# A change to a kernel

A Trainium2 kernel in raw Bass. Each change is traced through the code before it is run; then its result is given, and at the end why.

## The inputs

From the reference program:

~~~python
kernel_name = 'mk_gnn_ffn_d1_gnn_r8_21ac81'
~~~

The reference program's inputs, by name, type and shape:

~~~text
x: float32 [6250, 256]
src: int32 [206250]
dst: int32 [206250]
L0_gnn_W1: float32 [256, 256]
L0_gnn_b1: float32 [256]
L0_gnn_W2: float32 [256, 256]
L0_gnn_b2: float32 [256]
L0_ffn_Wr: float32 [256, 8]
L0_ffn_br: float32 [8]
L0_ffn_ln_g: float32 [8, 256]
L0_ffn_ln_b: float32 [8, 256]
L0_ffn_W1: float32 [8, 256, 1024]
L0_ffn_b1: float32 [8, 1024]
L0_ffn_W2: float32 [8, 1024, 256]
L0_ffn_b2: float32 [8, 256]
~~~

## The kernel

This version passes the check below. Parts that the changes do not touch are left out, as marked.

~~~python
import math
from contextlib import ExitStack
import concourse.bass as bass
from concourse import mybir
P = 128
D = 256
KF = D // P
NODES = 6250
BLOCKS = -(-NODES // P)
PAD_NODES = BLOCKS * P
ROWS = PAD_NODES + P
EDGES = 206250
EDGE_TILES = -(-EDGES // P)
WIN = 8
WINS = PAD_NODES // WIN
# ... lines 16 to 32 left out
fp16 = mybir.dt.float16
bf16 = mybir.dt.bfloat16
i32 = mybir.dt.int32
u16 = mybir.dt.uint16
ALU = mybir.AluOpType
ACT = mybir.ActivationFunctionType
AX = mybir.AxisListType
GRP = 13
GROUPS = EDGE_TILES // GRP
DIFFS = 6
HRING = 4
HTURNS = GROUPS // HRING
BANK = 512
RING = 4
U = 7
TURNS = BLOCKS // U
R = BLOCKS
LANES = 7
G = 3
ADJ_TURNS = BLOCKS
ADJ_ITEMS = ADJ_TURNS * R
BANKS = 4
COUNT_SCALE = 0.25
STEP = 2
BANK_ITEMS = 5
SPAN = BANK_ITEMS * STEP
BANKS_ALL = NODES // SPAN
COLS = -(-BANKS_ALL // P)
COL_ITEMS = BANK_ITEMS * P
ALL_ITEMS = COLS * COL_ITEMS
CELLS2 = STEP * BLOCKS
CHUNK = 4 * P
FOLDS = ((0, 2), (2, 4), (4, 5))
LANE_BANKS = 3
RING_BANKS = 4 * LANE_BANKS
SLOTS_R = RING_BANKS * BANK_ITEMS
SEEK_V = 3
FINE_V = 2
X_LOADS = 7
PAD_DST = 1 << 14
DENSE = 40
TAKEN = BLOCKS - DENSE
TAKE_MOST = 35
# ... lines 76 to 81 stand in the diff
TAKE_FROM, TAKE_END = 40, 505
TAKE_AT = [TAKE_FROM + i * (TAKE_END - TAKE_FROM) // len(TAKES) for i in range(len(TAKES))]
BANKS_D = DENSE * P // SPAN
COLS_D = BANKS_D // P
LAST = [(P * (b + 1) - 1) // SPAN for b in range(DENSE)]
FIRST_AT, FIRST_PARTS = 14, 6
assert FIRST_AT > LAST[0] + 1 and FIRST_AT + FIRST_PARTS < LAST[1] + BANKS
LAG_SUM, SUM_PARTS = 2, 10
LAG_COMBINE, LAG_HIGH, LAG_LOW = 12, 15, 28
X_EACH, X_RING = BLOCKS // X_LOADS, 2
XW_FIRST, XW_EACH = 17, 4
XW_LAST = XW_FIRST + (COLS - 1) * XW_EACH
LATE = BLOCKS - XW_LAST
LOW_LATER = 2
COL_BLOCKS = P * SPAN // P
PARTS = 5
ROW = D + EXPERTS
W_COLS = KF * HIDDEN
HELD = 4
W_EVERY = 3
TOP_ENDS = (8, 16, 24, 32, 40, 44, 49)
TOP_MOST = max(e - a for a, e in zip((0,) + TOP_ENDS, TOP_ENDS))
TOP_VALUE = 2048
VALUES = -(-PAD_NODES // TOP_VALUE)
LIST_RING = 4
ACT_VALUES, ACT_VALUES_LAST = 6, 4
M = 4
PAIR_TURNS = PAIRS // M
UNIT_COLS = PAIRS + -(-SINGLES // M) * M + 2
assert SINGLES >= EXPERTS and 2 * M < SINGLES + 1 and SINGLES <= 2 * M + 1
POOL_HOLDS = 3 * M + 3
assert NODES % SPAN == 0 and BLOCKS % X_LOADS == 0 and P % STEP == 0 and COLS + 2 <= X_LOADS
assert KF * HIDDEN == HB * D and TOP_ENDS[-1] == BLOCKS and VALUES * TOKEN_TILES <= BANK
assert W_EVERY * (2 * EXPERTS - 1) + 1 < BLOCKS
assert GROUPS * GRP == EDGE_TILES and HTURNS * HRING == GROUPS and TURNS * U == BLOCKS
assert R % LANES == 0 and G < BANKS and ITEMS <= ADJ_ITEMS and ADJ_ITEMS <= ITEM_COLS * P and PAIR_TURNS * M == PAIRS
PLAN_PARTS, PLAN = [], 0
for _places in (range(0, 17), range(17, 33), range(33, R)):
    _last = [min(_g + G, len(_places)) - 1 for _g in range(0, len(_places), G)]
    PLAN_PARTS.append((PLAN, _places, [_places[_j] for _j in _last]))
    PLAN += len(_places) + len(_last)
class Kernel:
    def __init__(self, nc, ctx, dram):
        self.nc, self.ctx, self.io = nc, ctx, dram
        self.top = (nc.sbuf_usable_end - BLOCKS * 2 * D * 2) // 64 * 64
    def sb(self, name, shape, dt):
        return self.ctx.enter_context(self.nc.sbuf_tensor(name, shape, dt))
    def dr(self, name, shape, dt):
        return self.nc.dram_tensor(name, shape, dt, kind="Internal").ap()
def local(nc, st, tag=""):
    def banks(name, shape, dt):
        n = -(-shape[1] // BANK) * BANK
        return st.enter_context(nc.psum_tensor(name + tag, [P, n], dt))[0:shape[0], 0:shape[1]]
# ... lines 135 to 142 left out
    return lambda name, shape, dt: st.enter_context(nc.sbuf_tensor(name + tag, shape, dt)), banks, sem
# ... lines 144 to 153 left out
def build_constants(k):
# ... lines 155 to 187 left out
    k.adj_in = [k.nc.alloc_semaphore(f"adj_in{q}") for q in range(ADJ_RING)]
    k.oh_at = (k.top - SLOTS_R * (P + CELLS2) * 2) // 64 * 64
    k.ring_at = (k.top - ADJ_RING * ADJ_HALF * P * 2) // 64 * 64
    k.adj_ring = nc.alloc_sbuf_tensor_at("adj_ring", [P, ADJ_RING, ADJ_HALF * P], fp16, offset=k.ring_at)
# ... lines 192 to 197 left out
ROW_ORDER = [r for n in range(BLOCKS) for r in rows_at(n)]
# ... lines 199 to 202 left out
ENDED = sorted(range(BLOCKS), key=lambda b: (DONE[b], b < DENSE))
PLACE = {b: i for i, b in enumerate(ENDED)}
def load_adj(k, eng, m):
    b, a = m // 2, m % 2 * ADJ_HALF
    n = min(ADJ_HALF, BLOCKS - a)
    eng.dma_start(k.adj_ring[:, m % ADJ_RING, 0:n * P], k.adj[b][:, a * P:(a + n) * P]).then_inc(k.adj_in[m % ADJ_RING], 16)
class Order:
    def __init__(self, taken):
        self.dense = DENSE if taken else BLOCKS
        self.slots = PARTS * self.dense
        done = {b: PARTS * b + PARTS - 1 for b in range(self.dense)}
        self.takes = {}
        begin = PARTS
        for g in range(BLOCKS - self.dense):
            end = PARTS * (1 + (g + 1) * (self.dense - 3) // TAKEN) + 1
            items = [i for i, (t, j) in enumerate(TAKES) if t == g]
            for i in items:
                self.takes[i] = begin + (i - items[0]) * (end + 1 - begin) // len(items)
            begin, done[self.dense + g] = end + 1, self.takes[items[-1]]
# ... lines 222 to 255 left out
def build_layer_one(k, gst):
# ... lines 257 to 259 left out
    k.rows = [own("rows0", [P, BLOCKS, 2 * D], fp16), nc.alloc_sbuf_tensor_at("rows1", [P, BLOCKS, 2 * D], fp16, offset=k.top)]
    xs = k.rows[1][:].bitcast(fp32)
    with ExitStack() as st:
        sb, pb, sem = local(nc, st)
        pool_of = k.rows[0][:].bitcast(i32).rearrange("p b d -> p (b d)")
# ... lines 265 to 321 left out
        code = spare[:, ALL_ITEMS:3 * ALL_ITEMS].bitcast(fp32).rearrange("p (c j e) -> p c j e", c=COLS, j=BANK_ITEMS)
        spare = spare[:, 3 * ALL_ITEMS:]
        to_lane = spare[:, 0:SPAN * P].rearrange("p (r n) -> p r n", r=SPAN)
        spare = spare[:, SPAN * P:]
        in_block = spare[:, 0:SPAN * COL_BLOCKS].rearrange("p (r b) -> p r b", r=SPAN)
        spare = spare[:, SPAN * COL_BLOCKS:]
        spread = spare[:, 0:SPAN * COLS * COL_BLOCKS].rearrange("p (r c b) -> p r c b", r=SPAN, c=COLS)
        below = oh_cell[:].rearrange("p r c -> p (r c)")[:, SLOTS_R * CELLS2 - ALL_ITEMS:]
        x_odd_at = k.oh_at + -(-2 * (2 * EDGE_TILES + 2 * COL_ITEMS) // 64) * 64
        x_odd = nc.alloc_sbuf_tensor_at("m_x_odd", [P, X_EACH, D], fp32, offset=x_odd_at)
        assert x_odd_at + X_EACH * D * 4 <= k.oh_at + 2 * (SLOTS_R * (P + CELLS2) - ALL_ITEMS)
        spare = oh_lane[:].rearrange("p r v -> p (r v)")
        junk_v, junk_a = (spare[:, n * EDGE_TILES:(n + 1) * EDGE_TILES].bitcast(bf16) for n in range(2))
        edges_h = spare[:, 2 * EDGE_TILES:2 * EDGE_TILES + 2 * COL_ITEMS].bitcast(i32).rearrange("p (j e) -> p j e", j=BANK_ITEMS)
        w = sb("m_w", [P, KF, D], fp32)
        brow = sb("m_b1", [P, D], fp32)
        x_even = sb("m_x_even", [P, TAKE_RING, D], fp32)
        x_bufs = (x_even, x_odd)
        act_in = sb("m_act_in", [P, 3, D], fp32)
        take_oh = sb("m_take_oh", [P, TAKE_HOTS * TAKE_GROUP, P], fp16)
        took = x_even[:].bitcast(fp16)
        assert nc.sbuf_base <= k.oh_at, nc.sbuf_base - k.oh_at
        ps = st.enter_context(nc.psum_tensor("mp", [P, BANKS * BANK], fp32))
        ps_o = [pb(f"mp_o{q}", [P, 2 * D], fp32) for q in range(2)]
        ps_x = [pb(f"mp_x{q}", [P, 2 * D], fp32) for q in range(2)]
        io_done, ones_done, signed_ready, below_ready, le_ready = (sem("m_" + x) for x in ("io", "ones", "signed", "below", "le_n"))
        (ids, step, heads_in, w_in, b_in, signs, tiles_ready, fine, first_ready, lanes_ready, codes_ready, t_done,
         t_copied, deg_ready, turn_ready, deg_t_done, rooted, dinv_ready, long_ready, long_done, fits_ready,
         var_ready, std_done, norm_ready, hi_done, lo_done) = (sem("m_" + x) for x in (
             "ids", "step", "heads_in", "w_in", "b_in", "signs", "tiles", "fine", "first", "lanes", "codes", "t_done",
             "t_copied", "deg", "turn", "deg_t", "rooted", "dinv", "long", "long_done", "fits", "var", "std",
             "norm", "hi", "lo"))
        (cells_ready, lane_ready, cell_ready, bank_done, emptied, looped, summed, half, agg_ready, act_ready,
         hi2_done, lo2_done, w_summed, w_ready, xw_done, xw_ready) = (sem("m_" + x) for x in (
             "cells", "lane_oh", "cell_oh", "bank", "emptied", "looped", "summed", "half", "agg", "act", "hi2", "lo2",
             "w_summed", "w_ready", "xw", "xw_ready"))
        valued, starts_sum, starts_ready, taken_in, take_ready, take_hot, take_used, rows0_out = (sem("m_" + x) for x in (
            "valued", "starts_sum", "starts", "taken_in", "take", "take_hot", "take_used", "rows0_out"))
        took_in = [sem(f"m_took{r}") for r in range(TAKE_RING)]
        xt_in = [sem(f"m_xt_in{g}") for g in range(X_LOADS)]
        x_in = [sem(f"m_x_in{g}") for g in range(X_LOADS)]
        chunk_in = [sem(f"m_chunk{c}") for c in range(COLS)]
# ... lines 364 to 369 stand in the diff
        def bank(n):
            return ps[:, (n % BANKS) * BANK:(n % BANKS + 1) * BANK]
        def slot(n):
            return n % RING_BANKS * BANK_ITEMS
        def ps_late(b):
            return (ps_x[0], ps_x[1], ps_o[1])[(b - XW_LAST) % 3][:, 0:D]
        def dst_blocks(n):
            return sorted({n * SPAN // P, (n * SPAN + SPAN - 1) // P})
        def turned(b):
            g, o = b // X_EACH, b % X_EACH * P
            return xs[:, g * X_EACH:(g + 1) * X_EACH, :].rearrange("p b d -> p (b d)").rearrange(
                "p (c n) -> p c n", c=KF)[:, :, o:o + P]
        def halves(ap):
            return ap.rearrange("p (c n) -> p c n", c=KF)
        def xw_between(c):
            return range(XW_FIRST + (c - 1) * XW_EACH, XW_FIRST + c * XW_EACH)
        def at_lag(n, lag):
            return [b for b in ENDED if DONE[b] + lag == n]
        def copies(c):
            return 2 * len(FOLDS) * (c + 1) if c < COLS_D else 2 * len(FOLDS) * COLS_D + len(FOLDS)
        def ps_sum(b):
            return ps_o[b % 2] if b < DENSE else ps_x[(b - DENSE) % 2]
        STEPS = max(DONE) + LAG_LOW + 1
        @block.sync
        def _(sp):
            with nc.allow_non_contiguous_dma(reason="the first edge of each tile"):
                sp.dma_start(heads, k.io["heads"][None, :].to_broadcast([P, EDGE_TILES])).then_inc(heads_in, 16)
            sp.dma_start(w[:], k.io["L0_gnn_W1"].rearrange("(c p) n -> p c n", p=P)).then_inc(w_in, 16)
            def load_turned(g):
                o, n = g * X_EACH * P, X_EACH * P
                sp.dma_start(xs[:, g * X_EACH:(g + 1) * X_EACH, :].rearrange("p b d -> p (b d)").rearrange("p (c n) -> p c n", c=KF),
                             k.io["x_turned"][:, o:o + n].rearrange("(c p) n -> p c n", p=P)).then_inc(xt_in[g], 16)
            def load_x(g):
                n = X_EACH
                if g >= X_RING:
                    sp.wait_ge(norm_ready, (g - X_RING + 1) * X_EACH)
                sp.dma_start(x_bufs[g % X_RING][:, 0:n, :],
                             k.io["x"][g * n * P:(g + 1) * n * P, :].rearrange("(b p) d -> p b d", p=P)).then_inc(x_in[g], 16)
            load_turned(0)
            load_x(0)
            load_turned(1)
            load_x(1)
# ... lines 412 to 431 left out
            def together():
                def store_rows(g):
                    n = BLOCKS // X_LOADS
                    sp.wait_ge(lo_done, last_row(g) + 1)
                    sp.dma_start(k.rows_d[0][g * n * P:(g + 1) * n * P, :].rearrange("(b p) d -> p b d", p=P),
                                 k.rows[0][:, g * n:(g + 1) * n, :]).then_inc(rows0_out, 16)
# ... lines 438 to 452 left out
                for n in range(STEPS):
# ... lines 454 to 456 left out
                    if n == BANKS_D:
                        sp.wait_ge(bank_done, BANKS_D)
# ... lines 459 to 462 left out
                    for b in at_lag(n, LAG_LOW):
                        sp.wait_ge(lo2_done, PLACE[b] + 1)
                        sp.dma_start(k.rows_d[1][b * P:(b + 1) * P, :], k.rows[1][:, b, :]).then_inc(k.rows1_out, 16)
# ... lines 466 to 471 left out
        def _(pool):
# ... lines 473 to 501 left out
            def loop(b):
                pool.wait_ge(emptied, LAST[b] + 1)
# ... lines 504 to 510 left out
            def together():
                takes = iter(range(len(TAKES)))
                i = next(takes)
                for n in range(STEPS):
# ... lines 515 to 521 left out
                    while i is not None and n >= (TAKE_FROM - 12 if i < TAKE_RING else TAKE_AT[i - TAKE_RING]):
                        take(i)
                        i = next(takes, None)
# ... lines 525 to 527 left out
        def _(dve):
# ... lines 529 to 652 left out
            def lows(rows):
                for r in rows:
                    dve.wait_ge(hi_done, ROW_PLACE[r] + 1)
                    src = turned(r) if r < XW_LAST else halves(ps_late(r))
                    nc.vector.scalar_tensor_tensor(halves(k.rows[0][:, r, D:2 * D]), src, scale_in[:, r:r + 1],
                                                   halves(k.rows[0][:, r, 0:D]), ALU.mult, ALU.subtract).then_inc(lo_done, 1)
            def combine(b):
                i = PLACE[b]
                q = i % 3
                dve.wait_ge(summed, i + 1)
                if i >= 3:
                    dve.wait_ge(lo2_done, i - 2)
# ... lines 665 to 672 left out
            def low_half(b):
                i = PLACE[b]
                dve.wait_ge(hi2_done, i + 1)
                nc.vector.tensor_tensor(k.rows[1][:, b, D:2 * D], act_in[:, i % 3, :], k.rows[1][:, b, 0:D],
                                        ALU.subtract).then_inc(lo2_done, 1)
            def takes():
# ... lines 679 to 695 left out
            def together():
                dve.wait_ge(b_in, 16)
                for n in range(STEPS):
                    if n < BANKS_D:
                        if n % LANE_BANKS == 0:
                            m = min(LANE_BANKS, BANKS_D - n)
# ... lines 702 to 724 left out
                    if n == 4:
                        dve.wait_ge(taken_in, 16 * TAKEN)
                        takes()
# ... lines 728 to 738 left out
        def _(pe):
# ... lines 740 to 766 left out
            def weigh(*blocks):
                for b in blocks:
# ... lines 769 to 771 left out
                    for c in range(KF):
                        mm = nc.tensor.matmul(ps_o[b % 2][:, 0:D], turned(b)[:, c, :], w[:, c, :], start=c == 0, stop=c == KF - 1)
# ... lines 774 to 794 left out
            for r in range(SPAN):
                mm = nc.tensor.matmul(ps_o[0][:, 0:COLS * COL_BLOCKS], to_lane[:, r, :], spread[:, r].rearrange("p c b -> p (c b)"),
# ... lines 797 to 805 left out
            def sum_part(b, part, parts):
                q = b % 2
                order = [s for s in ROW_ORDER if s != b] + [b]
                if part == 0:
                    if b >= 2:
                        pe.wait_ge(agg_ready, PLACE[b - 2] + 1)
                    pe.wait_ge(emptied, LAST[b] + 1)
                if b == 0:
                    pe.wait_ge(lo_done, ROW_PLACE[order[(part + 1) * BLOCKS // parts - 1]] + 1 if part < parts - 1 else BLOCKS)
                for i in range(part * BLOCKS // parts, (part + 1) * BLOCKS // parts):
                    s = order[i]
                    if s == b:
                        pe.wait_ge(looped, b + 1)
                    mm = nc.tensor.matmul(ps_o[q], counts[:, q, s, :], k.rows[0][:, s, :], start=i == 0, stop=i == BLOCKS - 1)
                if part == parts - 1:
                    mm.then_inc(summed, 1)
            def take(i):
                g, j = TAKES[i]
                b, r, h = DENSE + g, i % TAKE_RING, i // TAKE_GROUP
                if j == 0 and g >= 2:
                    pe.wait_ge(agg_ready, PLACE[b - 2] + 1)
                if i % TAKE_GROUP == 0:
                    pe.wait_ge(take_hot, h + 1)
                pe.wait_ge(took_in[r], 16 * (i // TAKE_RING + 1))
                nc.tensor.matmul(ps_sum(b), take_oh[:, h % TAKE_HOTS * TAKE_GROUP + i % TAKE_GROUP, :], took[:, r, :], start=j == 0,
                                 stop=False).then_inc(take_used, 1)
                if i + 1 == len(TAKES) or TAKES[i + 1][0] > g:
                    nc.tensor.matmul(ps_sum(b), k.ident_h[:], k.rows[0][:, b, :], start=False, stop=True).then_inc(summed, 1)
            def together():
                pe.wait_ge(t_copied, copies(COLS - 1))
                for n in range(max(DONE) + 1):
                    if n < BANKS_D:
                        if n % LANE_BANKS == 0:
                            pe.wait_ge(lane_ready, n // LANE_BANKS + 1)
                            pe.wait_ge(cell_ready, n // LANE_BANKS + 1)
                        if n >= BANKS:
                            pe.wait_ge(emptied, n - BANKS + 1)
                        for i in range(BANK_ITEMS):
                            mm = nc.tensor.matmul(bank(n)[:, i * CELLS2:(i + 1) * CELLS2], oh_lane[:, slot(n) + i, :],
                                                  oh_cell[:, slot(n) + i, :], start=True, stop=True)
                        mm.then_inc(bank_done, 1)
                    if n < LATE:
                        weigh_late(XW_LAST + n)
                    if FIRST_AT <= n < FIRST_AT + FIRST_PARTS:
                        sum_part(0, n - FIRST_AT, FIRST_PARTS)
                    for i, at in enumerate(TAKE_AT):
                        if at == n:
                            take(i)
                    for b in range(1, DENSE):
# ... lines 855 to 860 stand in the diff
        def _(act):
            act.wait_ge(ones_done, 1)
            nc.scalar.activation(k.held_act[:], k.ones[:, 0:1], ACT.Sign)
            act.wait_ge(cells_ready, 1)
            act.wait_ge(heads_in, 16)
            for c in range(SEEK_V, COLS):
                if c > SEEK_V:
                    act.wait_ge(signs, c - SEEK_V)
                nc.scalar.activation(junk_a, heads, ACT.Sign, bias=aim_neg[:, c, 0:1],
                                     accum_out=cnt[:, c:c + 1]).then_inc(signs, 1)
            act.wait_ge(signs, COLS - SEEK_V)
            def refine(c):
                act.wait_ge(chunk_in[c], 16)
                for j in range(FINE_V, BANK_ITEMS):
                    o = (j - FINE_V) * CHUNK
                    if c:
                        act.wait_ge(fine, (BANK_ITEMS - FINE_V) * (c - 1) + j - FINE_V + 1)
                    nc.scalar.activation(junk_a[:, o:o + CHUNK], chunk[:, c, :], ACT.Sign, bias=aim_neg[:, c, j:j + 1],
                                         accum_out=over[:, c, j - FINE_V:j - FINE_V + 1]).then_inc(fine, 1)
            def keep(*blocks):
                for b in blocks:
                    act.wait_ge(xw_done, b + 1)
                    nc.scalar.activation(turned(b), halves(ps_o[b % 2][:, 0:D]), ACT.Copy).then_inc(xw_ready, 1)
            refine(0)
            refine(1)
            keep(0, 1)
            refine(2)
            keep(2, 3)
            refine(3)
            keep(4, 5)
            refine(4)
            keep(*range(6, XW_FIRST))
            for c in range(COLS):
                beside = list(xw_between(c + 1)) if c + 1 < COLS else []
                if c == 4:
                    act.wait_ge(io_done, 8)
                    act.wait_ge(first_ready, COLS)
                    for g in range(TAKEN):
                        a, o = divmod((DENSE + g) * P, P * SPAN)
                        part, j = o // SPAN, o % SPAN // STEP
                        nc.scalar.activation(start_val[:, g:g + 1], first[:, a, j:j + 1], ACT.Copy,
                                             scale=k.ident[:, part:part + 1]).then_inc(valued, 1)
# ... lines 903 to 921 left out
            nc.scalar.activation(root[:], ps_o[0][:, 0:BLOCKS], ACT.Sqrt, bias=k.ones[:, 0:1]).then_inc(rooted, 1)
            def empty(n):
                act.wait_ge(bank_done, n + 1)
                items = bank(n)[:, 0:BANK_ITEMS * CELLS2].rearrange("p (a h d) -> p h a d", a=BANK_ITEMS, d=STEP)
                first_dst = n * SPAN
                for b in dst_blocks(n):
                    q = b % 2
                    if b >= 2 and b * P >= first_dst:
                        act.wait_ge(stored[q], 16 * (b // 2))
                        act.wait_ge(summed, PLACE[b - 2] + 1)
# ... lines 932 to 935 left out
                last.then_inc(emptied, 1)
            def together():
                for n in range(STEPS):
                    if n < BANKS_D:
# ... lines 940 to 942 left out
                    for r in rows_at(n):
# ... lines 944 to 947 left out
                        nc.scalar.activation(halves(k.rows[0][:, r, 0:D]), turned(r) if r < XW_LAST else halves(ps_late(r)), ACT.Copy,
                                             scale=scale_in[:, r:r + 1]).then_inc(hi_done, 1)
                    for b in at_lag(n, LAG_HIGH):
                        act.wait_ge(act_ready, PLACE[b] + 1)
                        nc.scalar.activation(k.rows[1][:, b, 0:D], act_in[:, PLACE[b] % 3, :], ACT.Copy).then_inc(hi2_done, 1)
            act.wait_ge(fits_ready, 1)
            choose(k, nc.scalar, together)
def build_general_tables(k, gst):
# ... lines 956 to 963 left out
    with ExitStack() as st:
        sb, pb, sem = local(nc, st)
        spare = k.rows[0][:].bitcast(i32).rearrange("p b d -> p (b d)")
        dst = spare[:, 0:EDGE_TILES]
        part = spare[:, 1 * EDGE_TILES:1 * EDGE_TILES + EDGE_TILES]
# ... lines 969 to 1028 left out
        def _(dve):
            def apart():
# ... lines 1031 to 1036 left out
                link(nc.vector.tensor_single_scalar(part[:], dst[:], 7, ALU.arith_shift_right))
                link(nc.vector.tensor_copy(hi[:], part[:]))
                link(nc.vector.tensor_single_scalar(part[:], dst[:], P - 1, ALU.bitwise_and))
                nc.vector.tensor_scalar(minus_lo[:], part[:], -1.0, None, ALU.mult).then_inc(minus_ready, 1)
                link(nc.vector.tensor_copy(lo[:], part[:]))
# ... lines 1042 to 1143 left out
        def _(pool):
            def apart():
# ... lines 1146 to 1151 left out
                for c in range(ITEM_COLS):
                    if c >= 4:
                        pool.wait_ge(cell_ready, c - 3)
                    for rows, name in ((rows_s, "src"), (rows_d, "dst")):
                        pool.indirect_dma_start(
                            out=rows[:, c % 4, :], out_offset=None, in_=k.io[name].rearrange("(t e) -> t e", e=P),
# ... lines 1158 to 1160 left out
        def _(pe):
            def apart():
# ... lines 1163 to 1182 left out
                for c in range(ITEM_COLS):
                    for j, rows, ready in ((0, rows_l, lane_ready), (1, rows_c, cell_ready)):
# ... lines 1185 to 1187 left out
                        nc.tensor.transpose(ps_t[(2 * c + j) % 4][:], rows[:, c % 4, :], k.ident[:]).then_inc(t_done, 1)
            apart()
def build_general_rows(k):
    nc = k.nc
    xs = k.rows[1][:].bitcast(fp32)
    with ExitStack() as st:
# ... lines 1194 to 1205 left out
        def _(dve):
# ... lines 1207 to 1211 left out
            def apart():
# ... lines 1213 to 1218 left out
                for b in range(BLOCKS):
                    hi, lo = k.rows[0][:, b, 0:D], k.rows[0][:, b, D:2 * D]
# ... lines 1221 to 1231 left out
def build_general_adjacency(k):
    nc = k.nc
    with ExitStack() as st:
# ... lines 1235 to 1241 left out
        ps = st.enter_context(nc.psum_tensor("jp", [P, BANKS * BANK], fp32))
        (iota_done, cells_ready, lane_ready, cell_ready, item_done, emptied, zeroed, block_ready, zeros_set, looped, held) = (
            sem("j_" + x) for x in ("iota", "cells", "lane", "cell", "item", "emptied", "zeroed", "block", "zeros", "looped", "held"))
        stored = [sem(f"j_stored{q}") for q in range(2)]
        block = st.enter_context(nc.Block())
        def bank(j):
            return ps[:, (j % BANKS) * BANK:(j % BANKS) * BANK + CELLS]
# ... lines 1249 to 1286 left out
        def _(pe):
            regs = [nc.tensor.alloc_register(f"j_plan{m}") for m in range(max(len(b) + len(w) for _, b, w in PLAN_PARTS))]
            def items(i, q, uses, first):
                for base, places, waits in PLAN_PARTS:
                    n = len(places) + len(waits)
                    nc.tensor.load(regs[0:n], k.plan[0:1, bass.ds(i * PLAN + base, n)])
                    banks = [nc.tensor.snap(g, min_val=0, max_val=(BANKS - 1) * BANK) for g in regs[0:len(places)]]
                    begun = [nc.tensor.snap(g, min_val=1, max_val=WINS) for g in regs[len(places):n]]
                    for j, r in enumerate(places):
                        if r % LANES == 0:
                            pe.wait_ge(lane_ready, i * (R // LANES) + (r // LANES + 1))
                        if j % G == 0:
                            pe.wait_ge(zeroed, begun[j // G])
                        pe.wait_ge(cell_ready, i * R + r + 1)
                        nc.tensor.matmul(ps[:, bass.ds(banks[j], CELLS)], oh_lane[:, r, :], oh_cell[:, r, :],
# ... lines 1302 to 1306 left out
        def _(act):
            regs = [nc.scalar.alloc_register(f"j_end{m}") for m in range(BLOCK_WINS)]
            def empty(i, q, uses, first):
# ... lines 1310 to 1313 left out
                def zero(j):
                    act.wait_ge(emptied, i * BLOCK_WINS + (j + 1))
                    nc.scalar.activation(bank(j), zeros[:], ACT.Copy).then_inc(zeroed, 1)
                for j in range(BLOCK_WINS):
                    act.wait_ge(item_done, ends[j])
                    nc.scalar.activation(counts[:, q, :, j * WIN:(j + 1) * WIN],
                                         bank(j).rearrange("p (h d) -> p h d", d=WIN), ACT.Copy,
                                         scale=COUNT_SCALE).then_inc(emptied, 1)
# ... lines 1322 to 1325 left out
            def apart():
                act.wait_ge(zeros_set, 1)
                for j in range(BANKS):
                    nc.scalar.activation(bank(j), zeros[:], ACT.Copy).then_inc(zeroed, 1)
# ... lines 1330 to 1341 left out
def build_general_layer(k):
    nc = k.nc
    with ExitStack() as st:
# ... lines 1345 to 1353 left out
        ps_o = [pb(f"p_o{i}", [P, 2 * D], fp32) for i in range(2)]
# ... lines 1355 to 1358 left out
        adj_in = [sem(f"_adj_in{q}") for q in range(2)]
        block = st.enter_context(nc.Block())
        WEIGHTS = 32
        rows = k.rows[0]
        @block.sync
        def _(sp):
            def body():
                sp.dma_start(w[:], k.io["L0_gnn_W1"].rearrange("(c p) n -> p c n", p=P)).then_inc(w_in, 16)
                sp.dma_start(brow[:], k.io["L0_gnn_b1"][None, :].to_broadcast([P, D])).then_inc(w_in, 16)
                for b in range(BLOCKS):
# ... lines 1369 to 1371 left out
                    sp.dma_start(adj[:, q, :], k.adj[b]).then_inc(adj_in[q], 16)
            body()
        @block.tensor
        def _(pe):
            def sum_part(b, part):
                q = b % 2
                if part == 0:
                    pe.wait_ge(adj_in[q], 16 * (b // 2 + 1))
                    if b >= 2:
                        pe.wait_ge(agg_ready, b - 1)
                for s in range(part * BLOCKS // PARTS, (part + 1) * BLOCKS // PARTS):
                    mm = nc.tensor.matmul(ps_o[q], adj[:, q, s * P:(s + 1) * P], rows[:, s, :], start=s == 0,
                                          stop=s == BLOCKS - 1)
                if part == PARTS - 1:
# ... lines 1386 to 1400 left out
            def body():
                pe.wait_ge(w_in, WEIGHTS)
                for b in range(BLOCKS + 1):
                    for part in range(PARTS):
                        if b < BLOCKS:
                            sum_part(b, part)
                        if part == 1 and 1 <= b <= BLOCKS:
                            turn_over(b - 1)
                        if part == 2 and 1 <= b <= BLOCKS:
# ... lines 1410 to 1412 left out
        def _(act):
# ... lines 1414 to 1418 left out
            def body():
                for b in range(BLOCKS):
# ... lines 1421 to 1423 left out
                    nc.scalar.activation(k.rows[1][:, b, 0:D], pre[:, q, :], ACT.Copy).then_inc(hi_done, 1)
            body()
        @block.vector
        def _(dve):
            def combine(b):
# ... lines 1429 to 1433 left out
                nc.vector.tensor_scalar(agg[:, q, :], ps_o[q][:, 0:D], d, None, ALU.mult).then_inc(half, 1)
                dve.wait_ge(half, b + 1)
                nc.vector.scalar_tensor_tensor(agg[:, q, :], ps_o[q][:, D:2 * D], d, agg[:, q, :], ALU.mult,
                                               ALU.add).then_inc(agg_ready, 1)
            def body():
                dve.wait_ge(w_in, WEIGHTS)
                for b in range(BLOCKS):
# ... lines 1441 to 1448 left out
                    nc.vector.tensor_tensor(k.rows[1][:, b, D:2 * D], pre[:, q, :], k.rows[1][:, b, 0:D],
                                            ALU.subtract).then_inc(lo_done, 1)
            body()
def build_layer_two(k, order):
    nc = k.nc
    with ExitStack() as st:
# ... lines 1455 to 1464 left out
        adj = k.adj_ring
# ... lines 1466 to 1491 left out
        gate = sb("_gate", [P, 2, BLOCKS], fp32)
        dense = sb("_dense", [P, BLOCKS, EXPERTS], fp32)
        assert nc.sbuf_base <= k.ring_at, nc.sbuf_base - k.ring_at
        late_at = [-(-(k.w_back_at + HELD * 4 * W_COLS * 2 + EXPERTS * D * 4) // 64) * 64]
        def late(name, shape, dt):
            o = late_at[0]
            n = math.prod(shape[1:]) * (2 if dt in (fp16, bf16) else 4)
            late_at[0] = o + -(-n // 64) * 64
            assert late_at[0] <= k.top + BLOCKS * 2 * D * 2
            return nc.alloc_sbuf_tensor_at(name + k.tag, shape, dt, offset=o)
        ranks = late("o_inner", [P, BLOCKS, EXPERTS], fp32)
        tot = late("o_tot", [P, EXPERTS, BLOCKS], fp32)
        cum = late("o_cum", [P, EXPERTS, BLOCKS], fp32)
        going = late("o_going", [P, EXPERTS, BLOCKS], fp32)
        cnt = late("o_cnt", [P, EXPERTS], fp32)
        cnt_i = late("o_cnt_i", [P, EXPERTS], i32)
        tiles_i = late("o_tiles_i", [P, 2, EXPERTS], i32)
        tiles = late("o_tiles", [P, 2, EXPERTS], fp32)
        apart = late("o_apart", [P, 2, EXPERTS], fp32)
        ends = late("o_ends", [P, 2, EXPERTS], fp32)
        ends_at = late("o_ends_at", [P, EXPERTS], fp32)
        begin = late("o_begin", [P, 2, EXPERTS], fp32)
        begin_at = late("o_begin_at", [P, EXPERTS], fp32)
        single = late("o_single", [P, 1], fp32)
        shift = late("o_shift", [P, EXPERTS], fp32)
        past = late("o_past", [P, BLOCKS, EXPERTS], fp32)
        single_end = late("o_single_end", [1, EXPERTS], fp32)
        unit_at = late("o_unit_at", [1, UNITS], fp32)
        in_pair = late("o_in_pair", [1, UNITS], fp32)
        slot_f = late("o_slot_f", [P, 2, BLOCKS], fp32)
        place = late("o_slot", [P, 2, BLOCKS], i32)
        part_i = late("o_part_i", [P, 2, 2, BLOCKS], i32)
        tile_b = late("o_tile_b", [P, BLOCKS, 2, 2], bf16)
        value_h = late("o_value_h", [P, BLOCKS, 2, 2], fp16)
        lane_s = late("o_lane", [P, BLOCKS, 2, 2], bf16)
        le = late("o_le", [1, 2, UNITS, EXPERTS - 1], fp32)
        te = late("o_te", [1, 2, UNITS], fp32)
        tile_row = late("o_tile_row", [P, TOKEN_TILES], bf16)
        oh_lane = late("o_oh_lane", [P, LIST_RING, 2 * U, P], fp16)
        oh_tile = late("o_oh_tile", [P, LIST_RING, 2 * U, TOKEN_TILES], fp16)
        found = late("o_found", [P, VALUES, TOKEN_TILES], fp32)
        total = late("o_total", [P, TOKEN_TILES], fp32)
# ... lines 1534 to 1539 stand in the diff
        ps_s = pb("p_s", [P, BANK], fp32)
        ps_in = ps_s[:, 0:BLOCKS * EXPERTS]
        ps_s = ps_s[:, 0:(2 * KF + HB) * EXPERTS]
        ps_tot = pb("p_tot", [P, BLOCKS * EXPERTS], fp32)
        ps_v = ps_o[0][:, 0:VALUES * TOKEN_TILES]
        (w_in, summed, half, agg_ready, agg_t_done, agg_copied, h_done, pre_ready, x2_ready, step,
         var_ready, root, xn_ready, logit, zero_set, zero_out) = (
            sem("_" + s) for s in ("w_in", "summed", "half", "agg", "agg_t", "agg_copied", "h", "pre", "x2",
                                    "step", "var", "root", "xn", "logit", "zero_set",
                                    "zero_out"))
        w_split, agg_low = sem("_w_split"), sem("_agg_low")
        wr_in, eps_set = sem("_wr_in"), sem("_eps_set")
        raw_in, w_hi, w_lo, w_out, small_in, small_t, top, gap_ready, exp_done, gates_ready, gates_out = (
            sem("_" + s) for s in ("raw_in", "w_hi", "w_lo", "w_out", "small_in", "small_t", "top", "gap", "exp", "gates",
                                    "gates_out"))
        base_set, both_ready, routed, pre_done, w_back, lanes_ready, hot_ready, tiles_ready, rest_ready, turn_done = (
            sem("o_" + x) for x in ("base", "both", "s", "pre", "w_back", "lanes", "hot", "tiles", "rest", "turn"))
        adj_in = k.adj_in
        took_in = [sem(f"_took_in{r}") for r in range(TAKE_RING)]
        half_used, take_hot, take_used = (sem("_" + s) for s in ("half_used", "take_hot", "take_used"))
        x_in = [sem(f"_x_in{q}") for q in range(2)]
        x2_out = [sem(f"_x2_out{q}") for q in range(2)]
        xn_out = [sem(f"_xn_out{q}") for q in range(2)]
        block = st.enter_context(nc.Block())
        STEPS = 2
        CHOOSE_LATER = 4
        WEIGHTS = 32
        LOADS = 2 * EXPERTS
        FIRST_OUT = 2 * HELD
        rows = k.rows[1]
        begins = (0,) + TOP_ENDS[:-1]
        def last_of(o, n):
            return max(o.place[b] for b in range(begins[n], TOP_ENDS[n]))
        def rank(o, n):
            return sum(last_of(o, m) < last_of(o, n) for m in range(len(TOP_ENDS)))
        def weigh_at(o, n):
            return choose_at(o, n) + 2
        def act_values(n):
            return ACT_VALUES if n < TURNS - 1 else ACT_VALUES_LAST
        def choose_at(o, n):
            return o.product[last_of(o, n)] + (2 if rank(o, n) == len(TOP_ENDS) - 1 else CHOOSE_LATER)
        def ps_sum(o, b):
            return ps_o[b % 2] if b < o.dense else ps_g[(b - o.dense) % 2]
# ... lines 1583 to 1587 left out
        def _(pool):
# ... lines 1589 to 1632 left out
            def program(o):
                for slot in range(o.end):
                    if slot == o.product[-1]:
                        list_constants()
                    for i in o.takes:
                        if slot == (0 if i < TAKE_RING else o.takes[i - TAKE_RING] + 1):
# ... lines 1639 to 1645 left out
            program(order)
# ... lines 1647 to 1650 left out
        def _(sp):
# ... lines 1652 to 1657 left out
                n = EXPERTS * KF
                sp.dma_start(gb_rows[0:n, :], k.io["L0_ffn_ln_g"].rearrange("e (c p) -> (e c) p", p=P)).then_inc(small_in, 16)
                sp.dma_start(gb_rows[n:2 * n, :], k.io["L0_ffn_ln_b"].rearrange("e (c p) -> (e c) p", p=P)).then_inc(small_in, 16)
                sp.dma_start(b1_rows, k.io["L0_ffn_b1"].rearrange("e (c p) -> (e c) p", p=P)).then_inc(small_in, 16)
            def next_adj(o, m):
                if m < ADJ_RING and o.takes:
                    return
                if m >= ADJ_RING and (m - ADJ_RING) % 2 == 0:
                    sp.wait_ge(half_used, (m - ADJ_RING) // 2 + 1)
                elif m >= ADJ_RING:
                    sp.wait_ge(summed, o.place[(m - ADJ_RING) // 2] + 1)
                load_adj(k, sp, m)
            def program(o):
                def load_x(i):
                    b, q = o.blocks[i], i % 2
                    if i >= 2:
                        sp.wait_ge(x2_ready, i - 1)
                    sp.dma_start(x[:, q, :], k.io["x"][b * P:(b + 1) * P, :]).then_inc(x_in[q], 16)
                    if i == 1:
                        small()
                for slot in range(o.end):
                    for m in range(2 * o.dense):
                        if slot == max(PARTS * (m - ADJ_RING + 1) // 2, 0):
                            next_adj(o, m)
                    for i in range(BLOCKS):
                        if slot == (0 if i < 2 else o.product[i - 2] + 3):
                            load_x(i)
            program(order)
            def load_back(e):
                sp.dma_start(k.w[:, e].rearrange("p m h n -> p (m h n)"), k.w_parts[e - HELD]).then_inc(w_back, 16)
            sp.wait_ge(w_out, 16 * (LOADS - FIRST_OUT))
            load_back(HELD)
            sp.wait_ge(summed, BLOCKS)
            sp.dma_start(k.b2[:], k.io["L0_ffn_b2"][None, :, :].to_broadcast([P, EXPERTS, D])).then_inc(w_back, 16)
            for q in range(2):
                sp.wait_ge(x2_out[q], 16 * ((BLOCKS + 1 - q) // 2))
                sp.wait_ge(xn_out[q], 16 * ((BLOCKS + 1 - q) // 2))
            sp.wait_ge(gates_out, 16 * len(TOP_ENDS))
            for e in range(HELD + 1, EXPERTS):
                load_back(e)
            sp.wait_ge(w_back, 16 * (EXPERTS - HELD + 1))
        @block.tensor
        def _(pe):
# ... lines 1701 to 1707 stand in the diff
                    mm = nc.tensor.matmul(ps_o[b % 2], adj[:, m % ADJ_RING, at:at + P], rows[:, s, :], start=s == 0,
                                          stop=s == BLOCKS - 1)
                    if s == ADJ_HALF - 1:
                        mm.then_inc(half_used, 1)
                if part == PARTS - 1:
                    mm.then_inc(summed, 1)
            def take(o, i):
                g, j = TAKES[i]
                b, r, h = o.dense + g, i % TAKE_RING, i // TAKE_GROUP
                if j == 0 and g >= 2:
                    pe.wait_ge(agg_ready, o.place[b - 2] + 1)
                if i % TAKE_GROUP == 0:
                    pe.wait_ge(take_hot, h + 1)
                pe.wait_ge(took_in[r], 16 * (i // TAKE_RING + 1))
                nc.tensor.matmul(ps_sum(o, b), take_oh[:, h % 2 * TAKE_GROUP + i % TAKE_GROUP, :], took[:, r, :], start=j == 0,
                                 stop=False).then_inc(take_used, 1)
                if i + 1 == len(TAKES) or TAKES[i + 1][0] > g:
                    nc.tensor.matmul(ps_sum(o, b), k.ident_h[:], rows[:, b, :], start=False, stop=True).then_inc(summed, 1)
            def turn_over(b):
                pe.wait_ge(agg_ready, b + 1)
                if b:
                    pe.wait_ge(agg_copied, b)
                    pe.wait_ge(agg_low, b)
                for c in range(KF):
                    mm = nc.tensor.transpose(ps_a[:, c * P:(c + 1) * P], agg[:, b % 2, c * P:(c + 1) * P], k.ident[:])
                mm.then_inc(agg_t_done, 1)
            def product(b):
                pe.wait_ge(agg_copied, b + 1)
                pe.wait_ge(agg_low, b + 1)
                if b:
                    pe.wait_ge(pre_ready, b)
                else:
                    pe.wait_ge(w_split, 2)
                n = 0
                for c in range(KF):
                    for xh, wh in ((0, 0), (0, 1), (1, 0)):
                        mm = nc.tensor.matmul(ps_h, agg_t[:, b % 2, xh, c * P:(c + 1) * P], w_parts[:, wh, c, :], start=n == 0,
                                              stop=n == 3 * KF - 1)
                        n += 1
                mm.then_inc(h_done, 1)
            def small():
                pe.wait_ge(small_in, 48)
                n = 2 * KF * EXPERTS
                nc.tensor.transpose(ps_s[:, 0:n], gb_rows, k.ident[0:n, 0:n])
                nc.tensor.transpose(ps_s[:, n:], b1_rows, k.ident[0:HB * EXPERTS, 0:HB * EXPERTS]).then_inc(small_t, 1)
            def program(o):
                for slot in range(o.product[-1] + 1):
                    b, part = divmod(slot, PARTS)
                    if b < o.dense:
                        sum_part(o, b, part)
                    for i in o.takes:
                        if o.takes[i] == slot:
# ... lines 1760 to 1764 left out
                    if slot == 3 * PARTS - 1:
                        small()
            program(order)
# ... lines 1768 to 1786 left out
        def _(act):
# ... lines 1788 to 1828 left out
            program(order)
# ... lines 1830 to 1839 left out
        def _(dve):
# ... lines 1841 to 1945 left out
            def program(o):
# ... lines 1947 to 1965 left out
                for slot in range(o.end):
# ... lines 1967 to 1971 left out
                    for h, a, m in take_groups():
                        if o.takes and slot == (0 if h < 2 else o.takes[a - TAKE_GROUP - 1] + 1):
                            take_one_hots(h, a, m)
                    if slot == 3 * PARTS:
# ... lines 1976 to 1991 left out
            program(order)
# ... lines 1993 to 2073 left out
def build_experts(k):
    nc = k.nc
    SPLITS = ((0, 0), (0, 1), (1, 0))
    HBANKS = HB * PAIR // BANK
    PER_BANK = HB // HBANKS
    YR = 4
    with ExitStack() as st:
        sb, pb, sem = local(nc, st, k.tag)
        stage = sb("f_stage", [P, 2 * M], i32)
        to = sb("f_to", [P, 2 * M], i32)
# ... lines 2084 to 2091 left out
        ps_h = [pb(f"fp_h{b}", [P, BANK], fp32) for b in range(HBANKS)]
# ... lines 2093 to 2121 left out
        def _(pool):
# ... lines 2123 to 2130 left out
            def additions(n, m, begun):
                for s in range(2):
                    i = (2 * m + s) % (2 * M)
                    pool.wait_ge(y_ready, done(n, m, s))
                    if begun or s:
# ... lines 2136 to 2193 left out
        def _(pe):
            regs = registers(k, nc.tensor, "f_pe", M + 1)
            def transposes(n, m, begun):
                for s in range(2):
                    i = (2 * m + s) % (2 * M)
                    pe.wait_ge(got[i], n * 16 + (32 if m == M else 16))
                    if begun:
# ... lines 2201 to 2204 left out
            def first_product(n, m, ex, begun):
# ... lines 2206 to 2208 left out
                for b in range(HBANKS):
                    if begun:
# ... lines 2211 to 2220 left out
            def second_product(n, m, ex, begun):
                q = m % 2
                for s in range(2):
                    if begun:
# ... lines 2225 to 2298 left out
        def _(act):
            regs = registers(k, nc.scalar, "f_act", M + 2)
            def affine(n, m, ex, begun):
                act.wait_ge(x_t, done(n, m, 1))
                if begun:
# ... lines 2304 to 2361 left out
        def _(dve):
            regs = registers(k, nc.vector, "f_dve", M + 2)
            def split(n, m, ex, begun):
                q = m % 2
                for s in range(2):
                    i = (2 * m + s) % (2 * M)
                    part = slice(s * P, (s + 1) * P)
# ... lines 2369 to 2373 left out
                    if begun:
                        dve.wait_ge(up, bank_done(n, m, HBANKS - 1, 2))
                    nc.vector.tensor_copy(xt[:, q, 0, :, part], src).then_inc(x_hi, 1)
                    dve.wait_ge(x_hi, done(n, m, s))
                    nc.vector.tensor_tensor(xt[:, q, 1, :, part], src, xt[:, q, 0, :, part], ALU.subtract).then_inc(x_lo, 1)
            def result(n, m, ex, begun):
                for s in range(2):
                    r = (2 * m + s) % YR
                    dve.wait_ge(down, done(n, m, s))
                    if begun:
# ... lines 2384 to 2391 left out
            def turn(n, first, last):
# ... lines 2393 to 2395 left out
                for m in range(M):
# ... lines 2397 to 2403 left out
                    for b in range(HBANKS):
                        part = slice(b * PER_BANK, (b + 1) * PER_BANK)
                        dve.wait_ge(act_done, bank_done(n, m, b))
                        nc.vector.tensor_copy(hh[:, q, 0, part], h32[:, part]).then_inc(h_hi, 1)
                        dve.wait_ge(h_hi, bank_done(n, m, b))
                        nc.vector.tensor_tensor(hh[:, q, 1, part], h32[:, part], hh[:, q, 0, part],
# ... lines 2410 to 2422 left out
            def halves_single(i):
                u = PAIRS + i
                dve.wait_ge(down, tiles_through(u - 2))
                for b in range(HBANKS):
                    part = slice(b * PER_BANK, (b + 1) * PER_BANK)
                    dve.wait_ge(act_done, unit_banks(u, b))
                    nc.vector.tensor_copy(hh[:, u % 2, 0, part, 0:P], h32[:, part, 0:P]).then_inc(h_hi, 1)
                    dve.wait_ge(h_hi, unit_banks(u, b))
                    nc.vector.tensor_tensor(hh[:, u % 2, 1, part, 0:P], h32[:, part, 0:P], hh[:, u % 2, 0, part, 0:P],
# ... lines 2432 to 2455 left out
def build(nc, io):
    with ExitStack() as ctx:
# ... lines 2458 to 2469 left out
        with nc.Else():
            with ExitStack() as gst:
                k.rows[0] = gst.enter_context(nc.sbuf_tensor("rows0_general", [P, BLOCKS, 2 * D], fp16))
# ... lines 2473 to 2479 left out
def build_rest(k, o):
    nc = k.nc
    k.tag = "" if o.takes else "_general"
    with ExitStack() as kst:
# ... lines 2484 to 2490 left out
        kst.enter_context(nc.sbuf_tensor("w_back" + k.tag, half, fp16))
        kst.enter_context(nc.sbuf_tensor("b2_held" + k.tag, [P, EXPERTS, D], fp32))
# ... lines 2493 to 2518 left out
~~~

## The check

Each version is built for the chip and then run in the instruction-level simulator with its race detector on. The run must end, and the outputs must be finite and agree with the reference within bounds. A version can fail by a data race, a semaphore race, a deadlock, NaN or inf, wrong values, a read of memory that it has not written, or a refusal by the build. The simulator fills memory that was never written with NaN and refuses most reads of bytes that still belong to an earlier tile.

## Change 1, to the kernel above

~~~diff
--- before.py
+++ after.py
@@ -76,6 +76,7 @@
 TAKE_LAST = 31
 TAKES = [(g, j) for g in range(TAKEN) for j in range(TAKE_MOST if g < TAKEN - 1 else TAKE_LAST)]
 TAKE_RING, TAKE_GROUP = 8, 5
+BEGUN = 12
 TAKE_HOTS, HOT_LAG = 3, 10
 ADJ_HALF, ADJ_RING = (BLOCKS + 1) // 2, 3
 TAKE_GROUPS = -(-len(TAKES) // TAKE_GROUP)
@@ -364,6 +365,7 @@
         got = [sem(f"m_got{c}") for c in range(COLS)]
         stored = [sem(f"m_stored{q}") for q in range(2)]
         block = st.enter_context(nc.Block())
+        k.first_sum = ps[:, 0:BANK]
         ps_n = ps[:, 0:COLS * SPAN]
         ps_l = ps[0:1, BANK:BANK + 1]
         ps_starts = ps[:, 3 * BANK:3 * BANK + TAKEN]
@@ -855,6 +857,11 @@
                         part = n - LAST[b] - LAG_SUM
                         if 0 <= part < SUM_PARTS:
                             sum_part(b, part, SUM_PARTS)
+                pe.wait_ge(k.adj_in[0], 16)
+                pe.wait_ge(emptied, BANKS_D)
+                pe.wait_ge(lo2_done, max(PLACE[s] for s in range(BEGUN)) + 1)
+                for s in range(BEGUN):
+                    nc.tensor.matmul(bank(0), k.adj_ring[:, 0, s * P:(s + 1) * P], k.rows[1][:, s, :], start=s == 0, stop=False)
             pe.wait_ge(fits_ready, 1)
             choose(k, nc.tensor, together)
         @block.scalar
@@ -1534,6 +1541,8 @@
         unused = late("o_unused", [P, TOKEN_TILES], fp32)
         value_base = late("o_value_base", [P, VALUES, TOKEN_TILES], fp32)
         ps_o = [pb(f"p_o{i}", [P, 2 * D], fp32) for i in range(2)]
+        if order.takes:
+            ps_o[0] = k.first_sum
         ps_a = pb("p_a", [P, D], fp32)
         ps_h = pb("p_h", [P, D], fp32)
         ps_g = [pb(f"p_g{i}", [P, 2 * D], fp32) for i in range(2)]
@@ -1701,7 +1710,8 @@
             def sum_part(o, b, part):
                 if part == 0 and b >= 2:
                     pe.wait_ge(agg_ready, o.place[b - 2] + 1)
-                for s in range(part * BLOCKS // PARTS, (part + 1) * BLOCKS // PARTS):
+                begun = BEGUN if b == 0 and o.takes else 0
+                for s in range(max(part * BLOCKS // PARTS, begun), (part + 1) * BLOCKS // PARTS):
                     m, at = 2 * b + s // ADJ_HALF, s % ADJ_HALF * P
                     if at == 0:
                         pe.wait_ge(adj_in[m % ADJ_RING], 16 * (m // ADJ_RING + 1))
~~~

### Trace

1. The hunks in order.
 - A constant `BEGUN = 12`.
 - In layer one, `k.first_sum = ps[:, 0:BANK]`, bank 0 of PSUM tensor `mp`.
 - At the end of the PE `together`, waits on `k.adj_in[0]`, `emptied` and `lo2_done`, then 12 matmuls from `k.adj_ring` slot 0 and `k.rows[1]` into `bank(0)`, with no stop.
 - In layer two, `ps_o[0] = k.first_sum` when `order.takes`.
 - `sum_part` skips s = 0..11 for b = 0, and with s = 0 its `adj_in` wait and its `start`.

2. Operands. `bank(0)` is `ps[:, 0:512]`: 512 fp32, 2 KiB, one bank. The stationary operand is 128 fp16 columns and the moving operand is `k.rows[1][:, s, :]` with 2*D = 512 columns of fp16. Both lie in SBUF and the output is in PSUM. The largest stationary column is 12*128 = 1536, inside ADJ_HALF*P = 25*128 = 3200. All are legal for TensorE.

3. Does bank 0 still have a layer-one user? BANKS_D = 40*128/10 = 512. Count banks 0, 4, ..., 508 use it; ACT drains each and increments `emptied` once, reaching 512 at n = 511. `emptied >= 512` therefore follows every drain. The late sums use `ps_o` and `ps_x`, as does `ps_late`; `ps_l` and `ps_starts` lie in banks 1 and 3. No bank conflict appears here.

4. Are rows 0..11 of `k.rows[1]` complete? ACT writes the high half and increments `hi2_done`. DVE waits `hi2_done, i + 1`, writes the low half and increments `lo2_done` in place order. Waiting for the largest place among the twelve, plus one, covers both halves of all twelve. The store on `sync` only reads them. `xs` aliases the same bytes, but `turned(b)` writes end before the row sums, and the PE stands after all of its own reads.

5. Who fills slot 0? `load_adj(k, eng, 0)` increments `adj_in[0]` by 16. Layer two returns early with `if m < ADJ_RING and o.takes`, so in this branch the first three loads come from elsewhere; the deciding lines near `if n == BANKS_D:` are left out. That printed line waits for all count matmuls, which frees the one-hot bytes under the ring. Only the full 16 means landed data for this single DMA, as the Trainium skill states under "Why a DMA increments its semaphore by 16 and not by 1". The wait uses 16.

6. Can the new waits form a cycle? They come after the loop over `max(DONE) + 1`, so every `summed` increment has been issued. `emptied` needs `bank_done`, already issued; `lo2_done` needs `summed` and ACT. The printed sync steps of `together` wait for `lo_done`, `bank_done` and `lo2_done`. Nothing printed waits for the twelve new matmuls, so no loop closes.

7. Layer-two trips for b = 0, with 49 blocks and 5 parts: bounds are 0, 9, 19, 29, 39, 49. Part 0 becomes range(12, 9), empty; part 1 is 12..18; part 2 is 19..28; part 4 ends at 48. No s is lost or doubled. `mm` is used only at part 4, or at s = 24 in part 2, where it exists. s = 25 still waits on `adj_in[1]`.

8. Is the dropped wait on `adj_in[0]` harmful? The PE has already met it in layer one. Slot 0 is reloaded by m = 3, which waits `half_used >= 1`, incremented by s = 24 of b = 0. The count 32 cannot arrive before that, so the first wait of 16 stays unambiguous.

9. Is the partial sum kept? The Trainium skill's page "PSUM — Partial Sum Buffer" says `first_mm` clears bits over the whole bank and later matmuls add where bits are set. s = 0 starts, s = 1..48 do not. Layer one holds 4 + 2 + 2 banks, layer two 2 + 1 + 1 + 2 + 1 + 1 = 8. `mp` and `p_o0` are both the first printed allocation, so both begin at the same bank under stack allocation. `p_a`, `p_h`, `p_g`, `p_s` and `p_tot` fall elsewhere. Takes go to `ps_g`; b = 1 goes to `ps_o[1]`; b = 2 waits for `agg_ready`.

10. Is the replaced name used consistently? `ps_v`, `ps_sum` and the sums read `ps_o[0]` after replacement. The general branch has no takes, keeps its own buffer and starts at s = 0, so a skipped `together` does no harm.

11. The riskiest access is s = 12 accumulating into a bank opened in the previous block. Bank accounting and the absence of another printed writer close it; the unseen adjacency load lines and the handle's use past its context remain small risks. The forecast is a pass.

Verdict before the run: it passes the check (chance of passing: 81 in 100).

### Result

The version passed the check.

## Why change 1 passed

A near version read memory that it had not written, or went out of bounds:

~~~text
RuntimeError: Attempt to read data for psum tensor rp_o0 (id: 6) accessed memory that's potentially conflicting with
  - mp (line 345, 
~~~

From that version to this one:

~~~diff
--- before.py
+++ after.py
@@ -366,4 +366,5 @@
         stored = [sem(f"m_stored{q}") for q in range(2)]
         block = st.enter_context(nc.Block())
+        k.first_sum = ps[:, 0:BANK]
         ps_n = ps[:, 0:COLS * SPAN]
         ps_l = ps[0:1, BANK:BANK + 1]
@@ -1541,4 +1542,6 @@
         value_base = late("o_value_base", [P, VALUES, TOKEN_TILES], fp32)
         ps_o = [pb(f"p_o{i}", [P, 2 * D], fp32) for i in range(2)]
+        if order.takes:
+            ps_o[0] = k.first_sum
         ps_a = pb("p_a", [P, D], fp32)
         ps_h = pb("p_h", [P, D], fp32)
~~~

The place most open to failure is block 0's sum, which crosses from one build block to the next. Twelve matmuls open it in `bank(0)` of `mp` with `start=s == 0`. Layer two continues it at s = 12 without a start, so it must find the same bytes and set written-bits.

The near version lacked `k.first_sum = ps[:, 0:BANK]` and `ps_o[0] = k.first_sum`. Layer two then reached the sum through its own `pb(f"p_o{i}", ...)`. The message says a read of psum tensor `rp_o0` touched memory potentially conflicting with `mp`. The two overlapped in place, but the bytes still belonged to `mp`. The message is cut off and names no instruction; likely it was the first access that needs the old partial sum.

The passing version carries the `mp` view forward, so writer, accumulator and reader share one tensor. The deciding rule, that most reads of bytes still owned by an earlier tensor are refused, comes from the check and the message. The skill's PSUM page ties the bits to physical PSUM, so aliasing tensors share them; on its account the name alone changes nothing on a chip (not run). Before the opening, `pe.wait_ge(emptied, BANKS_D)` requires all 512 count banks to be drained.

The trace in hindsight. The forecast was right. Step 9 decided where the sum lives, by assuming from printed allocation order that `mp` and `p_o0` begin together; the near message supports an overlap. Yet placement alone was not enough: ownership of the bytes had to be kept too. Placement still matters in the passing version, since the unused `p_o0` allocation is what would keep the other layer-two tensors off bank 0. Step 10 checked the replaced name's uses without saying why the name matters, and step 11 left the handle's use past its context as a doubt, which the pass settles for the simulator.

Step 3 omits `ps_n = ps[:, 0:COLS * SPAN]`, columns 0 to 49 of bank 0; it is a set-up view, and its last reader is not printed. Step 5 rests on left-out lines for the loads into slots 0 to 2. The recounts hold: 512 count banks, bounds 0, 9, 19, 29, 39, 49.

To carry over. When a PSUM accumulation is opened in one build block and finished in another, check that both go through the same tensor handle, because this simulator refuses most reads through a new tensor over the old one's bytes even where the addresses overlap.
